# A change to a kernel

A Trainium2 kernel in raw Bass. Each change is traced through the code before it is run; then its result is given, and at the end why.

## The inputs

From the reference program:

~~~python
kernel_name = 'mk_prb_d2_jaxref_r8_40acb0'
~~~

The reference program's inputs, by name, type and shape:

~~~text
L0_attn_x: float32 [4, 512, 128]
L0_attn_W_disp: float32 [128, 256]
L0_attn_W_val: float32 [128, 128]
L0_attn_rel_pos_emb: float32 [64, 16]
L0_attn_W_strain: float32 [16, 16]
L0_attn_W_pos: float32 [16, 16]
L0_attn_W_bond: float32 [16, 1]
L0_attn_W_dmg: float32 [16, 16]
L0_attn_b_dmg: float32 [16]
L0_attn_W_dmg_out: float32 [16, 1]
L0_attn_b_dmg_out: float32 [1]
L0_attn_W_cproj: float32 [128, 128]
L0_ffn_scale: float32 [128]
L0_ffn_gate_w: float32 [16, 128]
L0_ffn_gate_b: float32 [16]
L0_ffn_mlp1_w: float32 [16, 256, 128]
L0_ffn_mlp1_b: float32 [16, 256]
L0_ffn_mlp2_w: float32 [16, 128, 128]
L0_ffn_mlp2_b: float32 [16, 128]
L1_attn_w_qkv: float32 [128, 384]
L1_attn_w_out: float32 [128, 128]
L1_ffn_rw1: float32 [128, 512]
L1_ffn_rb1: float32 [512]
L1_ffn_rw2: float32 [512, 8]
L1_ffn_rb2: float32 [8]
L1_ffn_W1: float32 [8, 128, 512]
L1_ffn_b1: float32 [8, 512]
L1_ffn_W2: float32 [8, 512, 128]
L1_ffn_b2: float32 [8, 128]
~~~

## The kernel

This version passes the check below. Parts that the changes do not touch are left out, as marked.

~~~python
from contextlib import ExitStack
import concourse.bass as bass
from concourse import mybir
F32 = mybir.dt.float32
F32R = mybir.dt.float32r
I32 = mybir.dt.int32
U32 = mybir.dt.uint32
BF16 = mybir.dt.bfloat16
ALU = mybir.AluOpType
ACT = mybir.ActivationFunctionType
AX = mybir.AxisListType
P = 128
B, T, C = 4, 512, 128
NT = T // P
TT = B * NT
H0, BD, HS = 16, 16, 8
WIN = 64
G = 2
HG = H0 // G
PAD = WIN - 1
TP = PAD + T + 1
JQ = WIN // 4
NG = 8
ORDER = (1, 0, 2, 3)
E0, K0, I0 = 16, 4, 128
LIMIT, ALPHA = 7.0, 1.702
H1, HD = 16, 8
HQ = 4
# ... lines 29 to 33 left out
ROWS = 4 * GROUPS * P
# ... lines 35 to 38 left out
RING = 4
WIDE = 3
BLK = 32
SPAN = BLK + WIN - 1
# ... lines 43 to 55 stand in the diff
SCALE1 = float(C) ** -0.5
# ... lines 57 to 63 left out
def chain_of(engine, count):
    def link(instruction):
        engine.wait_ge(count.sem, count.inc(instruction))
# ... lines 67 to 81 stand in the diff
    ctx = ExitStack()
    with ctx:
        def sb(name, shape, dt=F32, where=ctx):
            return where.enter_context(nc.sbuf_tensor(name, shape, dt))
# ... lines 86 to 89 left out
        ident = sb("ident", [P, P])
# ... lines 91 to 101 left out
        with ExitStack() as l0:
            first_layer(nc, t_in, l0, sb, psum, sem, ident, ACC, nhalf, stats, mv, rstd, carried)
# ... lines 104 to 136 left out
def first_layer(nc, t_in, l0, sb, psum, sem, ident, ACC, nhalf, stats, mv, rstd, carried):
    x = t_in["L0_attn_x"].rearrange("b t c -> (b t) c").rearrange("(n p) c -> p n c", p=P)
    attT, wcp, route, b2r, d_zero, _ = carried
    xnT = sb("xnT", [P, B, TP], F32, l0)
    rows = sb("rows", [P, TT, XROW], F32, l0)
# ... lines 142 to 151 left out
    goali = sb("goali", [P, NTILE0], U32, l0)
# ... lines 153 to 158 left out
    index = sb("index", [E0, 32], F32, l0)
# ... lines 160 to 162 left out
    wad = sb("wad", [P, G, 2, P], F32, l0)
    PT = sb("PT", [P, WIN], F32, l0)
    lred = sb("lred", [P, 2, 4, 32], F32, l0)
    mz = sb("mz", [P, JQ, WIN], F32, l0)
    bdmg = sb("bdmg", [P, 1], F32, l0)
    bdo = sb("bdo", [P, 1], F32, l0)
    wval = sb("wval", [P, C], F32, l0)
    lones = sb("lones", [P, 4, 32], F32, l0)
# ... lines 171 to 176 stand in the diff
    d_attn_w, d_gate_w, d_mlp_w = sem("d_attn_w"), sem("d_gate_w"), sem("d_mlp_w")
    xs = nc.dram_tensor("xs", [ROWS, C], F32, kind="Internal").ap()
    carried[-1].append(xs)
    band = nc.dram_tensor("band", [NT, P, 32 * P], F32, kind="Internal").ap()
    xs0 = nc.dram_tensor("xs0", [ROWS0, XROW], F32, kind="Internal").ap()
# ... lines 182 to 198 stand in the diff
        wcol = sb("wcol", [P, 2], F32, su)
        wblk = sb("wblk", [P, 2, HG, BD], F32, su)
        rel = sb("rel", [WIN, BD], F32, su)
        relT = sb("relT", [BD, WIN], F32, su)
# ... lines 203 to 209 left out
        bpart = sb("bpart", [P, 4, P], BF16, su)
# ... lines 211 to 217 stand in the diff
        eq = sb("eq", [P, TT, E0], F32, su)
# ... lines 219 to 224 stand in the diff
        xn_ready, tf_ready = sem("xn_ready"), sem("tf_ready")
# ... lines 226 to 229 left out
        def _(sp):
            for b in range(B):
                sp.dma_start(X[:, NT * b:NT * b + NT, :], x[:, NT * b:NT * b + NT, :]).then_inc(d_x[b], 16)
            with nc.allow_non_contiguous_dma(reason="small weights"):
                sp.dma_start(w1r[:], dram_rows(t_in["L0_ffn_mlp1_w"], 0, [[2 * C, I0], [2 * I0 * C, E0], [1, C]])).then_inc(d_mlp_w, 16)
                sp.dma_start(w2r[:], t_in["L0_ffn_mlp2_w"].rearrange("e h i -> h e i")).then_inc(d_mlp_w, 16)
                sp.dma_start(wval[:], t_in["L0_attn_W_val"]).then_inc(d_small, 16)
                for half in range(2):
                    sp.dma_start(wcp[64 * half:64 * half + 64, :, :],
                                 t_in["L0_attn_W_cproj"].rearrange("(g r) n -> r g n", g=G)).then_inc(d_small, 16)
                sp.dma_start(b2r[:], t_in["L0_ffn_mlp2_b"]).then_inc(d_small, 16)
            sp.wait_ge(small_pool, 3)
            zeros = Z[:, ZQ:JQ, :].rearrange("p q t -> p (q t)")
            flat = xs0.rearrange("(p n) c -> p (n c)", p=P)
# ... lines 244 to 249 stand in the diff
            sp.wait_ge(mlp_sb, 8)
            sp.dma_start(w2d.rearrange("e p c -> p e c"), w2T[:]).then_inc(d_small, 16)
        @block.gpsimd
        def _(pool):
            link = chain_of(pool, s_pool)
            link(pool.memset(ident[:], 0.0))
            pool.affine_select(out=ident[:], in_=ident[:], compare_op=ALU.not_equal, fill=1.0, base=0,
                               pattern=[[-1, P]], channel_multiplier=1).then_inc(small_pool, 1)
            link(pool.memset(nhalf[:], -0.5))
            link(pool.memset(ones8[:], 1.0))
            link(pool.affine_select(out=mask8[:], in_=ones8[:], compare_op=ALU.is_ge, fill=0.0, base=0,
# ... lines 261 to 266 stand in the diff
                                    base=-PAD, pattern=[[1, WIN]], channel_multiplier=1))
# ... lines 268 to 280 left out
            pool.tensor_copy(mt2[:], mt[:].rearrange("t (q j) -> t q j", j=4).unsqueeze(2).to_broadcast([WIN, JQ, 32, 4])
                             ).then_inc(small_pool, 1)
# ... lines 283 to 422 left out
        def _(pe):
            def rows(b):
# ... lines 425 to 487 left out
            pe.wait_ge(small_pool, 4)
# ... lines 489 to 496 left out
    items_reduced, banks_free = sem("items_reduced"), sem("banks_free")
    strain_ready, gelu_done, th_ready = sem("strain_ready"), sem("gelu_done"), sem("th_ready")
    tok_turned, tok_moved, h_ready, xg_ready, sig_ready, s_ready, y_ready, y_used = (
        sem(n) for n in ("moe_turned", "moe_moved", "h_ready", "xg_ready", "sig_ready", "s_ready", "y_ready", "y_used"))
    d_scatter, d_w2, goals_ready = sem("d_scatter0"), sem("d_w2_"), sem("goals_ready")
    d_xl, d_ys, d_w1 = ([sem(f"{what}_{n}_") for n in range(2)] for what in ("d_xl", "d_ys", "d_w1"))
    d_yg = (d_parts, d_w2)
# ... lines 504 to 507 left out
    d_in = [[sem(f"d_band_in{k}_{half}") for half in range(2)] for k in range(NT)]
    band_pe, band_act, band_dve, vw_pe, vw_sb, nd_pe, rc_ready, att_ready = (
        sem(n) for n in ("band_pe", "band_act", "band_dve", "vw_pe", "vw_sb", "nd_pe", "rc_ready", "att_ready"))
    wide_zero, side_pe, side_sb = sem("wide_zero"), sem("side_pe"), sem("side_sb")
# ... lines 512 to 518 stand in the diff
            a = ACC[:, t, :]
            ins = v.scalar_tensor_tensor(out=a, in0=yg[k % 2][:, t, :], scalar=gates0[:, k, t:t + 1], in1=a, op0=ALU.mult, op1=ALU.add)
        ins.then_inc(added, 1)
    def gate_values(pool):
        link = chain_of(pool, s_pool)
        for k in range(K0):
            link(pool.tensor_tensor(gt, key, top[:, :, k:k + 1].to_broadcast([P, TT, E0]), ALU.subtract))
            link(pool.tensor_scalar(gt, gt, 0.0, 1.0, ALU.is_equal, ALU.mult))
            link(pool.tensor_tensor(gt, gt, route[:], ALU.mult))
# ... lines 528 to 533 stand in the diff
            w2s = sb(f"w2s{g}", [P, 4, C], F32, lp)
# ... lines 535 to 543 stand in the diff
                since = attT[0:E0, 0, 1, 2 * I0:2 * I0 + 2 * NTILE0].rearrange("p (n t) -> p n t", n=2)
                own = attT[0:E0, 0, 1, 2 * I0 + 2 * NTILE0:2 * I0 + 3 * NTILE0]
            rest = ring[:, RING - 1, 0]
            halves = ring[:, RING - 1, 1].bitcast(BF16)
            third = rest.rearrange("p b t -> p (b t)").bitcast(BF16)[:, 0:B * T].rearrange("p (b t) -> p b t", b=B)
            parts = (halves[:, :, 0:T], halves[:, :, T:2 * T], third)
            LG = psum(f"LG{g}", [P, 2, 2, T], lp)
            SD = psum(f"SD{g}", [P, 2, T], lp)
            PH = psum(f"PH{g}", [P, T], lp)
            PY = psum(f"PY{g}", [P, 4, C], lp)
            block = lp.enter_context(nc.Block())
# ... lines 555 to 561 stand in the diff
                    if n >= 2:
                        sp.wait_ge(tok_turned, n - 1)
                        sp.wait_ge(goals_ready, n - 1)
                    sp.dma_start(xl[:, n % 2], xs0[4 * P * n:4 * P * n + 4 * P, :].rearrange("(n p) c -> p n c", p=P)).then_inc(d_xl[n % 2], 16)
                def weights1(n):
                    if n >= 2:
                        sp.wait_ge(h_ready, n - 1)
                    for a in range(4):
                        e = sp.value_load(owneri[0:1, 4 * n + a:4 * n + a + 1], min_val=0, max_val=E0 - 1)
                        sp.dma_start(w1s[:, n % 2, a, :], w1d[bass.ds(e, 1), :, :].rearrange("o p i -> p (o i)")).then_inc(d_w1[n % 2], 16)
                def weights2(n):
                    if n:
                        sp.wait_ge(y_ready, n)
# ... lines 575 to 586 stand in the diff
                                     zeros.rearrange("p q t -> p (q t)").rearrange("p (g r) -> p g r", g=NG)).then_inc(d_zero, 16)
                    flat = xs.rearrange("(p n) c -> p (n c)", p=P)
                    span = GROUPS * 4 * C // 4
                    for i in range(4):
# ... lines 591 to 619 stand in the diff
                def goals(n):
                    pool.wait_ge(d_xl[n % 2], 16 * (n // 2 + 1))
                    slots, pairs = xl[:, n % 2, :, C:C + K0], xl[:, n % 2, :, C + K0:XROW]
# ... lines 623 to 625 left out
                    link(pool.tensor_tensor(match[:, :, 0:2], match[:, :, 0:2], match[:, :, 2:4], ALU.add))
# ... lines 627 to 649 stand in the diff
                                                    bounds_check=ROWS0 - 1, oob_is_err=True).then_inc(d_scatter, 16)
                goals(groups[0])
                for n in groups:
# ... lines 653 to 668 stand in the diff
                    if it > 7:
                        return
# ... lines 671 to 677 stand in the diff
                    v.wait_ge(th_ready, Q0 + q + 1)
                    t0 = first_step(4 * q)
                    zq = Z[:, q, t0:T]
# ... lines 681 to 723 left out
                def move_out(n):
                    if n is not None:
                        v.wait_ge(y_ready, n + 1)
                        if n >= 2:
                            v.wait_ge(d_ys[n % 2], 64 * (n // 2))
# ... lines 729 to 735 stand in the diff
                    item(5, it)
                    move_out(before)
# ... lines 738 to 747 left out
                    move_out(A)
# ... lines 749 to 770 stand in the diff
                glu_out(moe_groups(g, 7)[1])
                move_out(moe_groups(g, 7)[1])
                logits(1, 15)
            @block.scalar
            def _(act):
                def gelu(n, it):
# ... lines 777 to 779 left out
                        return
# ... lines 781 to 787 stand in the diff
                    f = 2 * pe_item(g, it, n)
                    tiles = ring[:, slot, 0, :, t0:T]
                    act.wait_ge(sd_ready, f + 1)
                    act.activation(ring[:, slot, 1, 0:2, t0:T], SD[:, :, t0:T], ACT.Gelu).then_inc(sd_taken, 1)
                    act.activation(tiles, tiles, ACT.Gelu)
                    act.wait_ge(sd_ready, f + 2)
                    act.activation(ring[:, slot, 1, 2:4, t0:T], SD[:, :, t0:T], ACT.Gelu).then_inc(gelu_done, 1)
# ... lines 795 to 801 stand in the diff
                                   bias=bdo[:, 0:1], scale=0.5).then_inc(th_ready, 1)
                def sig(n):
                    if n is not None:
                        act.wait_ge(xg_ready, n + 1)
                        act.activation(t2[:], xg[:], ACT.Tanh, scale=ALPHA / 2).then_inc(sig_ready, 1)
                def body(it):
# ... lines 808 to 816 left out
                    gelu(8, it)
# ... lines 818 to 826 stand in the diff
                    body(it)
            @block.tensor
            def _(pe):
                def reduce(n, it):
# ... lines 831 to 835 left out
                    slot, par, t0 = n % RING, q % 2, first_step(j)
                    if n % 4 == 0:
                        pe.wait_ge(banks_free, Q0 + q + 1)
                    pe.wait_ge(gelu_done, N0 + j + 1)
                    for s in range(2):
                        for b in range(B):
                            mm = pe.matmul(LG[32 * b:32 * b + 32, par, s, t0:T], lred[:, s, n % 4, :], ring[:, slot, s, b, t0:T],
                                           start=(n % 4 == 0), stop=(n % 4 == 3))
                    mm.then_inc(items_reduced, 1)
# ... lines 845 to 863 stand in the diff
                                      start=True, stop=False)
                    for i in range(2):
                        for q in range(4):
                            mm = pe.matmul(SD[32 * q:32 * q + 32, i, t0:T], eyes[0:96, 4, :], DS[0:96, q, 2 * half + i, PAD + t0:PAD + T],
                                           start=False, stop=True)
                    mm.then_inc(sd_ready, 1)
                def count():
# ... lines 871 to 884 left out
                def tables():
                    pe.wait_ge(small_dve, 7)
                    pe.matmul(PYf[:, 2 * P:2 * P + NTILE0], b1r[:, 0:2 * I0:2], own[:], start=True, stop=True)
                    pe.matmul(PYf[0:32, 3 * P:3 * P + NTILE0], index[:], own[:], start=True, stop=True).then_inc(small_pe, 1)
# ... lines 889 to 902 left out
                def expert_out(n):
                    if n is not None:
                        pe.wait_ge(s_ready, n + 1)
                        pe.wait_ge(d_w2, 64 * (n + 1))
                        pe.wait_ge(y_used, n)
                        for a in range(4):
                            mm = pe.matmul(PY[:, a, :], xg[:, P * a:P * a + P], w2s[:, a, :], start=True, stop=True)
                        mm.then_inc(y_ready, 1)
                def body(it):
                    A, B_ = moe_groups(g, it)
# ... lines 913 to 919 stand in the diff
                    strain(5, it, 0)
                    turn(B_)
                    strain(5, it, 1)
# ... lines 923 to 934 left out
                    strain(10, it, 0)
                    strain(10, it, 1)
                if g == 0:
# ... lines 938 to 953 stand in the diff
            rc = Z[:, 0, 0:2 * P].rearrange("p (a t) -> p a t", a=2)
            ZT = psum(f"ZT{g}", [P, JQ, P], sm)
            WB = psum(f"WB{g}", [P, 4, 4, P], sm)
            block = sm.enter_context(nc.Block())
            M0 = NT * g
# ... lines 959 to 962 left out
            def parts_of(k):
                return ((0, HALF), (HALF, NG)) if k == 0 else ((0, NG),)
            def scored(k):
# ... lines 966 to 971 stand in the diff
                if k == 0 and part == 0 or 0 < k < NT - 1:
                    return d_out[k], 16 * (g + 1)
                return d_out[NT - 1], 32 * g + (32 if k else 16)
# ... lines 975 to 979 left out
            def read(engine, k, half, only=None):
                engine.wait_ge(wide_zero, (WIDE + 1) * g + min(k, WIDE - 1) + 1)
                if k >= WIDE:
                    engine.wait_ge(band_pe, 8 * (M0 + k - WIDE + 1))
                for part, (f, l) in enumerate(parts_of(k)):
                    if only not in (None, part):
                        continue
                    engine.wait_ge(*written(k, part))
# ... lines 988 to 1003 stand in the diff
                def write(k):
                    for part, (f, l) in enumerate(parts_of(k)):
# ... lines 1006 to 1011 stand in the diff
# ... lines 1012 to 1015 left out
                if g == G - 1:
                    for k in range(2):
# ... lines 1018 to 1023 stand in the diff
                v.tensor_tensor(zh, zh, mz[:], ALU.add).then_inc(zm_ready, 1)
                def weigh(k):
                    m, par = M0 + k, k % 2
# ... lines 1027 to 1030 left out
                    for f, l in parts_of(k):
                        v.tensor_reduce(mx[:, par, 4 * f:4 * l], zt[:, 4 * f:4 * l], AX.XY, ALU.max).then_inc(mx_ready, 1)
                        v.wait_ge(mx_ready, 5 * g + (k + 1 if k else f // HALF) + 1)
                        v.tensor_tensor(diffs[par][:, 4 * f:4 * l], zt[:, 4 * f:4 * l],
                                        mx[:, par, 4 * f:4 * l].unsqueeze(2).unsqueeze(3).to_broadcast([P, 4 * (l - f), JQ, 4]),
                                        ALU.subtract).then_inc(zs_ready, 1)
                def turn(k):
                    if k == 0:
                        v.wait_ge(ex_ready, 5 * g + 5)
                    for i in range(1, 8, 2):
                        v.wait_ge(band_pe, 8 * (M0 + k) + i + 1)
                        v.tensor_copy(wtT[:, 4 * i:4 * i + 4, :], turned(i)).then_inc(band_dve, 1)
# ... lines 1043 to 1048 left out
                def bias(i):
                    v.wait_ge(side_pe, 2 * i + 2)
                    a = ACC[:, NT * i:NT * i + NT, :]
                    v.tensor_tensor(a, a, WB[:, 2], ALU.add).then_inc(side_sb, 1)
                for k in range(NT):
                    weigh(k)
                if g == G - 1:
                    for k in range(2):
                        add_rows(v, k, 0)
# ... lines 1058 to 1063 stand in the diff
                        bias(k)
# ... lines 1065 to 1069 left out
            def _(act):
                def weigh(k):
                    if k >= 2:
                        for part in range(len(parts_of(k - 2))):
                            act.wait_ge(*written(k - 2, part))
                    for f, l in parts_of(k):
                        act.wait_ge(zs_ready, 5 * g + (k + 1 if k else f // HALF) + 1)
                        act.activation(zs[:, k % 2, f:l].rearrange("p g s n -> p g n s"),
                                       diffs[k % 2].rearrange("p (g n) q j -> p g n (q j)", n=4)[:, f:l], ACT.Exp).then_inc(ex_ready, 1)
# ... lines 1079 to 1085 stand in the diff
                def values(k):
                    m, par = M0 + k, k % 2
# ... lines 1088 to 1094 left out
                def turn(k):
                    if k == 0:
                        act.wait_ge(ex_ready, 5 * g + 5)
                    for i in range(0, 8, 2):
                        act.wait_ge(band_pe, 8 * (M0 + k) + i + 1)
                        act.copy(wtT[:, 4 * i:4 * i + 4, :], turned(i)).then_inc(band_act, 1)
# ... lines 1101 to 1104 left out
                act.wait_ge(wide_zero, (WIDE + 1) * (g + 1))
# ... lines 1106 to 1115 stand in the diff
                    m, ti = M0 + k, ORDER[k]
# ... lines 1117 to 1120 left out
                    for q in range(JQ):
                        mm = pe.transpose(scored(k)[:, q, :], Z[:, q, P * ti:P * ti + P], ident[:])
                    mm.then_inc(zt_ready, 1)
# ... lines 1124 to 1130 stand in the diff
                    for n in range(NT):
                        t = NT * (i // 2) + n
                        if i % 2 == 0:
                            mm = pe.transpose(WB[0:E0, 2, n, :], route[:, t, :], ident[:])
                        else:
                            mm = pe.matmul(WB[:, 2, n, :], rtT[:, n, :], b2r[:], start=True, stop=True)
                    mm.then_inc(side_pe, 1)
# ... lines 1138 to 1145 left out
                def turn(k):
                    m, par = M0 + k, k % WIDE
                    for i in range(8):
                        for part, (f, l) in enumerate(parts_of(k)):
                            if i == f:
                                for half in range(2):
                                    pe.wait_ge(*landed(k, part, half))
                        before = max(4 * m + i // 2 - 1, 0)
# ... lines 1154 to 1160 stand in the diff
                    pe.wait_ge(band_act, 4 * m + 4)
# ... lines 1162 to 1186 left out
                values(0)
# ... lines 1188 to 1201 stand in the diff
    attT, wcp, route, b2r, d_zero, (xs,) = carried
    ys = nc.dram_tensor("ys", [ROWS, C], F32, kind="Internal").ap()
# ... lines 1204 to 1247 left out
    with ExitStack() as su:
# ... lines 1249 to 1275 left out
        def _(pool):
# ... lines 1277 to 1295 left out
            def rows(lo, hi, dst):
# ... lines 1297 to 1372 left out
    KS = sb("KS", [P, 2, HQ, T], F32R, l1)
    QS = sb("QS", [P, 2, HQ, T], F32R, l1)
# ... lines 1375 to 1386 left out
    yo = sb("yo", [P, 2, 4, C], F32, l1)
# ... lines 1388 to 1437 left out
    for s in range(STAGES):
        for n in range(steps[s]):
            both = len(fronts[s]) > 0 and len(backs[s]) > 0
            for k, tasks in ((0, fronts[s]), (1, backs[s])):
                if n < len(tasks):
                    slot = k if both else n % 2
                    if k == 0 and s == 1 and n % 2 and n < START_STEP - 1:
                        slot = 3
# ... lines 1446 to 1463 left out
    def hi_of(b, name):
        slot = slot_of(b, name)
        return hi[slot if slot < 2 else int(name[1])]
    def pairs_of(b, name):
        slot = slot_of(b, name)
        return SS[:, slot, :, :] if slot < 2 else PHh[:].rearrange("p n a t -> p n (a t)")
    def bank_of(b, name):
        slot = slot_of(b, name)
# ... lines 1472 to 1520 left out
    def _(sp):
# ... lines 1522 to 1525 left out
        def store(n):
            sp.wait_ge(y_out, n + 1)
            sp.dma_start(ys[4 * P * n:4 * P * n + 4 * P, :].rearrange("(n p) c -> p n c", p=P), yo[:, n % 2, :, :]).then_inc(d_yo[n % 2], 16)
# ... lines 1529 to 1543 left out
        for kind, n in pieces:
# ... lines 1545 to 1554 left out
        for half in range(2):
# ... lines 1556 to 1560 left out
    def _(pool):
# ... lines 1562 to 1570 left out
        def ranks():
            pool.wait_ge(gate_ready, 1)
            before, tot = counts[:, 0], counts[:, 1]
# ... lines 1574 to 1609 left out
        def slots(k):
# ... lines 1611 to 1615 left out
        def scatter(k):
            for t in range(TT):
                pool.indirect_dma_start(xs[:, :], bass.IndirectOffsetOnAxis(ap=sloti[:, k, t:t + 1], axis=0), XN[:, t, :], None,
                                        bounds_check=ROWS - 1, oob_is_err=True).then_inc(d_scatter, 16)
# ... lines 1620 to 2123 left out
~~~

## The check

Each version is built for the chip and then run in the instruction-level simulator with its race detector on. The run must end, and the outputs must be finite and agree with the reference within bounds. A version can fail by a data race, a semaphore race, a deadlock, NaN or inf, wrong values, a read of memory that it has not written, or a refusal by the build. The simulator fills memory that was never written with NaN and refuses most reads of bytes that still belong to an earlier tile. The race detector takes semaphore waits and drains, with what follows from them, as order. Queue order serves between TensorE's matmuls and transposes, except in the row-tile case below; on another engine it does not order a compute instruction's write after an earlier compute instruction's read, whatever the distance. It also counts as data races, when nothing orders them, two engines on one PSUM bank and 32-partition quadrant, reads included; two matmuls from different row tiles of one tiling mode into one bank and quadrant; and two Pool instructions in which different Q7 cores both read or both write the same 16 partitions, the cores being counted from each operand's start partition. A wait on an engine's compute instruction covers its earlier compute instructions. Most reads of SBUF or PSUM bytes last written under another tensor's name are refused, padding included.

## Change 1, to the kernel above

~~~diff
--- before.py
+++ after.py
@@ -43,13 +43,13 @@
 PE_ITEMS = (1, 2, 4, 5, 7)
 FIRST_PE_ITEMS = (4, 5, 7)
 NPE = len(PE_ITEMS)
-LOOP_PE = 7 * NPE + len(FIRST_PE_ITEMS)
 TILES0 = B * T * K0 // P + E0 - 1
 GROUPS0 = -(-TILES0 // 4)
 NTILE0 = 4 * GROUPS0
 ROWS0 = NTILE0 * P
 ZQ = 12
-MOE_ITS = ((5, 6, 7), (0, 1, 2, 3, 4, 5, 6))
+MOE = ({5: (None, 0), 6: (1, 2), 7: (3, 4)},
+       {**{it: (5 + 2 * it, 6 + 2 * it) for it in range(7)}, 7: (19, None)})
 XROW = C + 2 * K0
 PAIRS0 = B * T * K0
 XZ = -(-NTILE0 * XROW // 2048)
@@ -67,15 +67,13 @@
     return link
 def first_step(j):
     return WIN - 4 - 4 * (j // 4)
-def pe_items(it):
-    return PE_ITEMS if it else FIRST_PE_ITEMS
+def pe_items(g, it):
+    return PE_ITEMS if g or it else FIRST_PE_ITEMS
 def pe_item(g, it, n):
-    return LOOP_PE * g + (NPE * it - NPE + len(FIRST_PE_ITEMS) if it else 0) + pe_items(it).index(n)
+    before = NPE * (8 * g + it) - (NPE - len(FIRST_PE_ITEMS) if g or it else 0)
+    return before + pe_items(g, it).index(n)
 def moe_groups(g, it):
-    if it not in MOE_ITS[g]:
-        return None, None
-    first = 2 * (len(MOE_ITS[0]) * g + MOE_ITS[g].index(it))
-    return first, first + 1
+    return MOE[g].get(it, (None, None))
 def dram_rows(tensor, offset, dims):
     return bass.AP(tensor=tensor.tensor, offset=tensor.offset + offset, ap=dims)
 def build(nc, t_in, out):
@@ -171,6 +169,9 @@
     eyes = sb("eyes", [P, 5, 32], BF16, l0)
     AD = sb("AD", [P, 2, B, TP], F32, l0)
     Z = sb("Z", [P, JQ, T], F32, l0)
+    DSf = sb("DSf", [P, 2 * B * TP], F32, l0)
+    DS = DSf[:].bitcast(BF16).rearrange("p (q b t) -> p q b t", q=4, b=B)
+    yo = rows[:].rearrange("p t x -> p (t x)")[:, 0:8 * C].rearrange("p (a n c) -> p a n c", a=2, n=4)
     d_x = [sem(f"d_x{b}") for b in range(B)]
     ad_pe, ad_sb, d_parts, parts_act, parts_dve = (
         sem(n) for n in ("ad_pe", "ad_sb", "d_parts", "parts_act", "parts_dve"))
@@ -182,17 +183,38 @@
     ys0 = nc.dram_tensor("ys0", [PAIRS0 + ROWS0, C], F32, kind="Internal").ap()
     w1d = nc.dram_tensor("w1d", [E0, P, I0], F32, kind="Internal").ap()
     w2d = nc.dram_tensor("w2d", [E0, P, C], F32, kind="Internal").ap()
+    onesd = nc.dram_tensor("onesd", [3, 4 * B * TP], BF16, kind="Internal").ap()
     d_xs0, d_small = sem("d_xs0"), sem("d_small")
     small_pe, small_act, small_dve, small_pool = sem("small_pe"), sem("small_act"), sem("small_dve"), sem("small_pool")
     s_pool, s_dve = Count(sem("su_pool")), Count(sem("su_dve"))
+    def ones_rows(sp):
+        sp.dma_start(DS[96:99].rearrange("p q b t -> p (q b t)"), onesd[:]).then_inc(d_parts, 16)
+    def clear_edges(pool):
+        pool.memset(DS[0:96, :, :, 0:PAD], 0.0)
+        pool.memset(DS[0:96, :, :, PAD + T:TP], 0.0).then_inc(small_pool, 1)
+    def send_parts(sp, g, parts):
+        sp.wait_ge(small_pool, 5 + g)
+        for n, ready, count in ((0, parts_act, 1), (1, parts_act, 2), (2, parts_dve, 2)):
+            sp.wait_ge(ready, 2 * g + count)
+            for q in range(4):
+                sp.dma_start(DS[32 * n:32 * n + 32, q, :, PAD:PAD + T], parts[n][32 * q:32 * q + 32]).then_inc(d_parts, 16)
+    def strained(v, tile, j, s):
+        t0 = first_step(j)
+        extra = bdmg[:, 0:1] if s else PT[:, j:j + 1]
+        return v.scalar_tensor_tensor(out=tile[:, s, :, t0:T], in0=AD[:, s, :, j + t0:j + T], scalar=extra,
+                                      in1=AD[:, s, :, PAD + t0:PAD + T], op0=ALU.add, op1=ALU.subtract)
+    def store(pool, n):
+        pool.wait_ge(y_used, n + 1)
+        for a in range(4):
+            pool.indirect_dma_start(ys0[:, :], bass.IndirectOffsetOnAxis(ap=goali[:, 4 * n + a:4 * n + a + 1], axis=0), yo[:, n % 2, a, :],
+                                    None, bounds_check=PAIRS0 + ROWS0 - 1, oob_is_err=True).then_inc(d_ys[n % 2], 16)
     with ExitStack() as su:
-        w1T = sb("w1T", [P, E0, I0], F32, su)
-        w2T = sb("w2T", [P, E0, C], F32, su)
         tT = sb("tT", [P, B, T], F32, su)
         X = sb("X", [P, TT, C], F32, su)
         XN = sb("XN", [P, TT, C], F32, su)
         w1r = sb("w1r", [P, E0, C], F32, su)
         w2r = sb("w2r", [P, E0, C], F32, su)
+        mt2 = sb("mt2", [WIN, JQ, 32, 4], F32, su)
         wdisp = sb("wdisp", [P, G, P], F32, su)
         wdispT = sb("wdispT", [P, G, P], F32, su)
         wrep = sb("wrep", [P, 2, BD], F32, su)
@@ -211,7 +233,6 @@
         mask8 = sb("mask8", [P, HG], F32, su)
         ones8 = sb("ones8", [P, HG], F32, su)
         mt = sb("mt", [WIN, WIN], F32, su)
-        mt2 = sb("mt2", [WIN, JQ, 32, 4], F32, su)
         norms = sb("norms", [P, B, 2, NT], F32, su)
         gsc = sb("gsc", [P, TT, E0], F32, su)
         m8 = sb("m8", [P, TT, 8], F32, su)
@@ -219,6 +240,10 @@
         c0 = sb("c0", [P, TT, E0], F32, su)
         c1 = sb("c1", [P, TT, E0], F32, su)
         small = sb("small", [P, 2, TT], F32, su)
+        onesb = sb("onesb", [P, 3 * 4 * B * TP // P], BF16, su)
+        beyond_ring = sb("beyond_ring", [P, 464], F32, su)
+        w1T = sb("w1T", [P, E0, I0], F32, su)
+        w2T = sb("w2T", [P, E0, C], F32, su)
         S = [psum(f"su{i}", [P, 512], su) for i in range(8)]
         block = su.enter_context(nc.Block())
         mv_ready, norm_ready = sem("mv_ready"), sem("norm_ready")
@@ -244,6 +269,9 @@
             for i in range(XZ):
                 w = min(2048, NTILE0 * XROW - 2048 * i)
                 sp.dma_start(flat[:, 2048 * i:2048 * i + w], zeros[:, 0:w]).then_inc(d_xs0, 16)
+            sp.dma_start(onesd.rearrange("r n -> (r n)").rearrange("(p n) -> p n", p=P), onesb[:]).then_inc(d_xs0, 16)
+            sp.wait_ge(d_xs0, 16 * (XZ + 1))
+            ones_rows(sp)
             sp.wait_ge(d_small, 64)
             sp.wait_ge(mlp_sb, 4)
             sp.dma_start(w1d.rearrange("e p i -> p e i"), w1T[:]).then_inc(d_small, 16)
@@ -261,6 +289,7 @@
                                     pattern=[[-BD, HG]], channel_multiplier=1))
             pool.affine_select(out=mask8[:], in_=mask8[:], compare_op=ALU.is_ge, fill=0.0, base=BD - 1,
                                pattern=[[BD, HG]], channel_multiplier=-1).then_inc(small_pool, 1)
+            pool.memset(onesb[:], 1.0)
             pool.memset(Z[:, ZQ:JQ, :], 0.0).then_inc(small_pool, 1)
             pool.wait_ge(small_pool, 3)
             link(pool.affine_select(out=mt[:], in_=Z[0:WIN, ZQ, 0:WIN], compare_op=ALU.is_ge, fill=MASKED,
@@ -512,7 +541,7 @@
     def fetch(sp, k):
         sp.dma_start(yg[k % 2], ys0[B * T * k:B * T * k + B * T, :].rearrange("(n p) c -> p n c", p=P)).then_inc(d_yg[k % 2], 16)
     def add_rows(v, k, half):
-        v.wait_ge(d_yg[k % 2], (192 * G, 64 * GROUPS0)[k % 2] + 16 * (k // 2 + 1))
+        v.wait_ge(d_yg[k % 2], (208 * G, 64 * GROUPS0)[k % 2] + 16 * (k // 2 + 1))
         if k or half:
             v.wait_ge(added, 2 * k + half)
         for t in range(8 * half, 8 * half + 8):
@@ -528,6 +557,8 @@
             for w in (8, 4, 2):
                 link(pool.tensor_tensor(gt[:, :, 0:w], gt[:, :, 0:w], gt[:, :, w:2 * w], ALU.add))
             link(pool.tensor_tensor(gates0[:, k, :], gt[:, :, 0], gt[:, :, 1], ALU.add))
+    ring = sb("ring", [P, RING, 2, B, T], F32, l0)
+    slots = [ring[:, n].rearrange("p s b t -> p (s b t)") for n in range(RING)]
     for g in range(G):
         with ExitStack() as lp:
             w1s = sb(f"w1s{g}", [P, 2, 4, I0], F32, lp)
@@ -535,9 +566,6 @@
             xl = sb(f"xl{g}", [P, 2, 4, XROW], F32, lp)
             xsT, t2 = attT[:, G - 1, 0, :], attT[:, G - 1, 1, :]
             xg = sb(f"xg{g}", [P, T], F32, lp)
-            yo = sb(f"yo{g}", [P, 2, 4, C], F32, lp)
-            ring = sb(f"ring{g}", [P, RING, 2, B, T], F32, lp)
-            DS = sb(f"DS{g}", [P, 4, B, TP], BF16, lp)
             if g == 0:
                 tiles_m, tiles_n = attT[0:E0, 0, 0, 2 * P:3 * P], attT[0:E0, 0, 0, 3 * P:3 * P + NTILE0]
                 tiles, held = attT[0:E0, 0, 0, T - 1:T], attT[0:E0, 0, 0, T - 1 - TT:T - 1]
@@ -555,7 +583,7 @@
             N0 = g * WIN
             Q0 = g * JQ
             PYf = PY[:].rearrange("p n c -> p (n c)")
-            groups = [n for it in MOE_ITS[g] for n in moe_groups(g, it)]
+            groups = [n for it in sorted(MOE[g]) for n in MOE[g][it] if n is not None]
             @block.sync
             def _(sp):
                 def tokens(n):
@@ -575,12 +603,13 @@
                     for a in range(4):
                         e = sp.value_load(owneri[0:1, 4 * n + a:4 * n + a + 1], min_val=0, max_val=E0 - 1)
                         sp.dma_start(w2s[:, a, :], w2d[bass.ds(e, 1), :, :].rearrange("o p c -> p (o c)")).then_inc(d_w2, 16)
-                sp.wait_ge(small_pool, 5 + 2 * g)
-                for n, ready, count in ((0, parts_act, 1), (1, parts_act, 2), (2, parts_dve, 2)):
-                    sp.wait_ge(ready, 2 * g + count)
-                    for q in range(4):
-                        sp.dma_start(DS[32 * n:32 * n + 32, q, :, PAD:PAD + T], parts[n][32 * q:32 * q + 32]).then_inc(d_parts, 16)
+                first, end = groups[0], groups[-1] + 1
+                if g:
+                    tokens(first)
+                    tokens(first + 1)
+                    weights1(first)
                 if g == 0:
+                    send_parts(sp, 0, parts)
                     zeros = Z[:, ZQ:JQ, :]
                     for par in range(NT):
                         sp.dma_start(band[par].rearrange("p (g r) -> p g r", g=NG)[:, :, 4 * WIN:],
@@ -591,29 +620,20 @@
                         sp.dma_start(flat[:, span * i:span * i + span], zeros.rearrange("p q t -> p (q t)")[:, 0:span]).then_inc(d_zero, 16)
                     sp.wait_ge(d_small, 96)
                     sp.wait_ge(small_dve, 8)
-                first, end = groups[0], groups[-1] + 1
-                weights1(first)
+                if g == 0:
+                    weights1(first)
                 weights1(first + 1)
                 weights2(first)
                 if g == 0:
                     sp.wait_ge(d_scatter, 16 * TT * K0)
-                tokens(first)
-                tokens(first + 1)
-                for n in range(first, end, 2):
-                    if n > first:
-                        weights2(n)
+                    tokens(first)
+                    tokens(first + 1)
+                for n in groups:
                     if n + 2 < end:
                         weights1(n + 2)
                         tokens(n + 2)
-                        weights1(n + 3)
-                    weights2(n + 1)
-                    if n + 2 < end:
-                        tokens(n + 3)
-                for n in range(2):
-                    sp.wait_ge(d_ys[n], 64 * (end // 2))
-                if g == G - 1:
-                    fetch(sp, 0)
-                    fetch(sp, 1)
+                    if n + 1 < end:
+                        weights2(n + 1)
             @block.gpsimd
             def _(pool):
                 link = chain_of(pool, s_pool)
@@ -627,23 +647,16 @@
                     link(pool.tensor_tensor(goal[:], match[:, :, 0], match[:, :, 1], ALU.add))
                     link(pool.tensor_tensor(goal[:], goal[:], spare[:, 4 * n:4 * n + 4], ALU.add))
                     pool.tensor_copy(goali[:, 4 * n:4 * n + 4], goal[:]).then_inc(goals_ready, 1)
-                def store(n):
-                    pool.wait_ge(y_used, n + 1)
-                    for a in range(4):
-                        pool.indirect_dma_start(ys0[:, :], bass.IndirectOffsetOnAxis(ap=goali[:, 4 * n + a:4 * n + a + 1], axis=0), yo[:, n % 2, a, :],
-                                                None, bounds_check=PAIRS0 + ROWS0 - 1, oob_is_err=True).then_inc(d_ys[n % 2], 16)
                 if g == 0:
                     pool.sem_inc(items_reduced, RING)
                     pool.sem_inc(banks_free, 2)
-                pool.memset(DS[0:96, :, :, 0:PAD], 0.0)
-                pool.memset(DS[0:96, :, :, PAD + T:TP], 0.0).then_inc(small_pool, 1)
-                pool.memset(DS[96:99], 1.0).then_inc(small_pool, 1)
-                pool.wait_ge(small_pool, 6 + 2 * g)
+                    clear_edges(pool)
+                pool.wait_ge(small_pool, 5 + g)
                 for q in range(JQ - 1 if g else ZQ):
                     pool.memset(Z[:, q, 0:first_step(4 * q)], 0.0)
                 if g == 0:
                     pool.wait_ge(small_dve, 6)
-                    pool.wait_ge(d_xs0, 16 * XZ)
+                    pool.wait_ge(d_xs0, 16 * (XZ + 1))
                     for t in range(TT):
                         for k in range(K0):
                             pool.indirect_dma_start(xs0[:, :], bass.IndirectOffsetOnAxis(ap=sloti[:, t, k:k + 1], axis=0), rows[:, t, :], None,
@@ -653,16 +666,13 @@
                     if n < groups[-1]:
                         goals(n + 1)
                     pool.wait_ge(goals_ready, n + 1)
-                    store(n)
+                    if g or n < groups[-1]:
+                        store(pool, n)
             @block.vector
             def _(v):
                 link = chain_of(v, s_dve)
                 def strain(n, j, s):
-                    slot, t0 = n % RING, first_step(j)
-                    extra = bdmg[:, 0:1] if s else PT[:, j:j + 1]
-                    return v.scalar_tensor_tensor(out=ring[:, slot, s, :, t0:T], in0=AD[:, s, :, j + t0:j + T],
-                                                  scalar=extra, in1=AD[:, s, :, PAD + t0:PAD + T],
-                                                  op0=ALU.add, op1=ALU.subtract)
+                    return strained(v, ring[:, n % RING], j, s)
                 def item(n, it):
                     if n >= 8:
                         n, it = n - 8, it + 1
@@ -671,7 +681,7 @@
                     j = 8 * it + n
                     v.wait_ge(items_reduced, N0 + j + 1)
                     ins = strain(n, j, 0)
-                    if n not in pe_items(it):
+                    if n not in pe_items(g, it):
                         ins = strain(n, j, 1)
                     ins.then_inc(strain_ready, 1)
                 def logits(par, q):
@@ -729,7 +739,7 @@
                         v.tensor_copy(yo[:, n % 2], PY[:]).then_inc(y_used, 1)
                 def body(it):
                     A, B_ = moe_groups(g, it)
-                    before = moe_groups(g, it - 1)[1]
+                    before = moe_groups(g, it - 1)[1] if it else None
                     move_in(A)
                     glu_out(before)
                     item(4, it)
@@ -749,22 +759,21 @@
                     logits(0, 2 * it)
                     item(10, it)
                     item(11, it)
-                v.wait_ge(items_reduced, N0 + 1)
-                strain(0, 0, 0)
-                v.wait_ge(parts_act, 2 * g + 1)
-                v.tensor_tensor(rest, AD[:, 1, :, PAD:PAD + T], parts[0], ALU.subtract).then_inc(parts_dve, 1)
                 if g == 0:
+                    v.wait_ge(items_reduced, 1)
+                    strain(0, 0, 0)
+                    v.wait_ge(parts_act, 1)
+                    v.tensor_tensor(rest, AD[:, 1, :, PAD:PAD + T], parts[0], ALU.subtract).then_inc(parts_dve, 1)
                     expert_tiles()
-                strain(0, 0, 1).then_inc(strain_ready, 1)
-                if g == 0:
+                    strain(0, 0, 1).then_inc(strain_ready, 1)
                     token_slots()
-                v.wait_ge(parts_act, 2 * g + 2)
-                v.tensor_tensor(parts[2], rest, parts[1], ALU.subtract).then_inc(parts_dve, 1)
+                    v.wait_ge(parts_act, 2)
+                    v.tensor_tensor(parts[2], rest, parts[1], ALU.subtract).then_inc(parts_dve, 1)
                 item(1, 0)
                 if g == 0:
                     tile_tables()
                 item(2, 0)
-                v.wait_ge(d_parts, 192 * (g + 1))
+                v.wait_ge(d_parts, 208 * (g + 1))
                 item(3, 0)
                 for it in range(8):
                     body(it)
@@ -781,7 +790,7 @@
                     j, slot = 8 * it + n, n % RING
                     t0 = first_step(j)
                     act.wait_ge(strain_ready, N0 + j + 1)
-                    if n not in pe_items(it):
+                    if n not in pe_items(g, it):
                         tiles = ring[:, slot, :, :, t0:T]
                         act.activation(tiles, tiles, ACT.Gelu).then_inc(gelu_done, 1)
                         return
@@ -795,7 +804,7 @@
                 def tanh(par, q):
                     act.wait_ge(items_reduced, RING + N0 + 4 * q + 4)
                     if (g, q) == (0, ZQ):
-                        act.wait_ge(d_xs0, 16 * XZ)
+                        act.wait_ge(d_xs0, 16 * (XZ + 1))
                         act.wait_ge(d_zero, 128)
                     t0 = first_step(4 * q)
                     act.activation(Z[:, q, t0:T], LG[:, par, 1, t0:T], ACT.Tanh,
@@ -818,9 +827,10 @@
                     gelu(9, it)
                     sig(B_)
                     tanh(1, 2 * it + 1)
-                act.copy(parts[0], AD[:, 1, :, PAD:PAD + T]).then_inc(parts_act, 1)
-                act.wait_ge(parts_dve, 2 * g + 1)
-                act.copy(parts[1], rest).then_inc(parts_act, 1)
+                if g == 0:
+                    act.copy(parts[0], AD[:, 1, :, PAD:PAD + T]).then_inc(parts_act, 1)
+                    act.wait_ge(parts_dve, 1)
+                    act.copy(parts[1], rest).then_inc(parts_act, 1)
                 gelu(0, 0)
                 gelu(1, 0)
                 for it in range(8):
@@ -845,19 +855,19 @@
                 def strain(n, it, half):
                     if n >= 8:
                         n, it = n - 8, it + 1
-                    if it > 7 or n not in pe_items(it):
+                    if it > 7 or n not in pe_items(g, it):
                         return
                     j = 8 * it + n
                     t0 = first_step(j)
                     if half:
                         pe.wait_ge(sd_taken, pe_item(g, it, n) + 1)
-                    elif n != pe_items(it)[0]:
-                        pe.wait_ge(gelu_done, N0 + 8 * it + pe_items(it)[pe_items(it).index(n) - 1] + 1)
+                    elif n != pe_items(g, it)[0]:
+                        pe.wait_ge(gelu_done, N0 + 8 * it + pe_items(g, it)[pe_items(g, it).index(n) - 1] + 1)
                     elif it:
                         pe.wait_ge(gelu_done, N0 + 8 * it - 8 + PE_ITEMS[-1] + 1)
-                    if n == FIRST_PE_ITEMS[0] and it == 0 and half == 0:
-                        pe.wait_ge(small_pool, 6 + 2 * g)
-                        pe.wait_ge(d_parts, 192 * (g + 1))
+                    if n == pe_items(g, 0)[0] and it == 0 and half == 0:
+                        pe.wait_ge(small_pool, 5 + g)
+                        pe.wait_ge(d_parts, 208 * (g + 1))
                     for i in range(2):
                         for q in range(4):
                             pe.matmul(SD[32 * q:32 * q + 32, i, t0:T], eyes[0:99, q, :], DS[0:99, q, 2 * half + i, j + t0:j + T],
@@ -913,7 +923,7 @@
                     reduce(1, it)
                     hidden(A)
                     strain(4, it, 0)
-                    expert_out(moe_groups(g, it - 1)[1])
+                    expert_out(moe_groups(g, it - 1)[1] if it else None)
                     reduce(2, it)
                     strain(4, it, 1)
                     reduce(3, it)
@@ -938,16 +948,24 @@
                     count()
                     starts()
                     tables()
+                strain(1, 0, 0)
+                strain(1, 0, 1)
                 reduce(0, 0)
                 turn(moe_groups(g, 0)[0])
+                strain(2, 0, 0)
+                strain(2, 0, 1)
                 for it in range(8):
                     body(it)
                 expert_out(moe_groups(g, 7)[1])
         with ExitStack() as sm:
-            vp = sb(f"vp{g}", [P, 2, 8, HG, 32], F32, sm)
-            zs = sb(f"zs{g}", [P, 2, NG, WIN, 4], F32, sm)
+            wide = [flat.rearrange("p (g r n) -> p g r n", g=NG, r=P) for flat in (slots[1], DSf[:, 0:NG * P * 4], slots[0])]
+            vp = slots[2].rearrange("p (a n h e) -> p a n h e", a=2, n=8, h=HG)
+            zs = slots[3].rearrange("p (a g s n) -> p a g s n", a=2, g=NG, s=WIN)
+            rest = ring[:, 3, 0]
+            halves = ring[:, 3, 1].bitcast(BF16)
+            third = rest.rearrange("p b t -> p (b t)").bitcast(BF16)[:, 0:B * T].rearrange("p (b t) -> p b t", b=B)
+            parts = (halves[:, :, 0:T], halves[:, :, T:2 * T], third)
             rtT = chosen_key[0:E0].rearrange("p a t e -> p (a t e)").rearrange("p (n t) -> p n t", n=NT)
-            wide = sb(f"wide{g}", [P, WIDE, NG, P, 4], F32, sm)
             wtT = sb(f"wtT{g}", [P, 32, P], F32, sm)
             diffs = [wtT[:, 16 * n:16 * n + 16, :].rearrange("p a t -> p (a t)").rearrange("p (n q j) -> p n q j", n=32, j=4) for n in range(2)]
             mx = sb(f"mx{g}", [P, 2, 32], F32, sm)
@@ -966,6 +984,8 @@
                 return WF if k % 2 else ZT[:]
             def turned(i):
                 return banks[i % 4]
+            def sides(k):
+                return (((0,), (1, 2, 3)), ((4,), ()), ((5,), (6,)), ((7,), ()))[k] if g == 0 else ((2 * k,), (2 * k + 1,))
             def summed(k):
                 return ZT[:, 8:12, :] if k % 2 else WB[:, 3]
             def written(k, part):
@@ -988,16 +1008,20 @@
                     for s0 in range(0, 64, BLK):
                         r0 = 64 * half + s0
                         rows = dram_rows(band, (k * P + r0) * 32 * P + 4 * P * f, [[32 * P - 4, BLK], [4 * P, l - f], [1, 4 * SPAN]])
-                        engine.dma_start(wide[r0:r0 + BLK, k % WIDE, f:l, s0:s0 + SPAN, :].rearrange("r g s n -> r g (s n)"), rows
+                        engine.dma_start(wide[k % WIDE][r0:r0 + BLK, f:l, s0:s0 + SPAN, :].rearrange("r g s n -> r g (s n)"), rows
                                          ).then_inc(landed(k, part, half)[0], 16)
             @block.gpsimd
             def _(pool):
+                if g == 0:
+                    store(pool, MOE[0][7][1])
                 for n in range(WIDE):
-                    pool.memset(wide[:, n], 0.0).then_inc(wide_zero, 1)
-                pool.memset(vp[:], 0.0).then_inc(wide_zero, 1)
+                    pool.memset(wide[n], 0.0).then_inc(wide_zero, 1)
+                pool.memset(vp, 0.0).then_inc(wide_zero, 1)
                 for k in range(NT):
                     read(pool, k, 1)
                 if g == 0:
+                    pool.wait_ge(band_pe, 8 * (M0 + 2))
+                    clear_edges(pool)
                     gate_values(pool)
             @block.sync
             def _(sp):
@@ -1006,6 +1030,11 @@
                         sp.wait_ge(ex_ready, 5 * g + (k + 2 if k else part + 1))
                         sp.dma_start(band[k].rearrange("p (g r) -> p g r", g=NG)[:, f:l, 0:4 * WIN],
                                      zs[:, k % 2, f:l].rearrange("p g s n -> p g (s n)")).then_inc(written(k, part)[0], 16)
+                if g == G - 1:
+                    for n in range(2):
+                        sp.wait_ge(d_ys[n], 32 * GROUPS0)
+                    fetch(sp, 0)
+                    fetch(sp, 1)
                 write(0)
                 read(sp, 0, 0, 0)
                 write(1)
@@ -1018,6 +1047,10 @@
                         sp.wait_ge(added, 2 * k + 2)
                         fetch(sp, k + 2)
                 read(sp, NT - 1, 0)
+                if g == 0:
+                    sp.wait_ge(band_pe, 8 * (M0 + 2))
+                    ones_rows(sp)
+                    send_parts(sp, 1, parts)
             @block.vector
             def _(v):
                 zh = Z[:, :, 0:WIN]
@@ -1058,6 +1091,16 @@
                         add_rows(v, k, 1)
                 for k in range(NT):
                     turn(k)
+                    if (g, k) == (0, 1):
+                        v.wait_ge(parts_act, 3)
+                        v.tensor_tensor(rest, AD[:, 1, :, PAD:PAD + T], parts[0], ALU.subtract).then_inc(parts_dve, 1)
+                    if (g, k) == (0, 2):
+                        v.wait_ge(parts_act, 4)
+                        v.tensor_tensor(parts[2], rest, parts[1], ALU.subtract).then_inc(parts_dve, 1)
+                    if (g, k) == (0, 3):
+                        strained(v, ring[:, 0], 0, 1)
+                        v.wait_ge(ad_sb, 16)
+                        strained(v, ring[:, 0], 0, 0).then_inc(strain_ready, 1)
                     divide(k)
                     if g == G - 1:
                         v.wait_ge(added, 2 * max(k, 1) + 2)
@@ -1079,7 +1122,7 @@
                 def side(i):
                     if g < G - 1:
                         act.wait_ge(ad_pe, 8 + i + 1)
-                        act.copy(AD[:, i // 4, i % 4, PAD:PAD + T], WB[:, 2].rearrange("p n t -> p (n t)")).then_inc(ad_sb, 1)
+                        act.copy(AD[:, 1 - i // 4, i % 4, PAD:PAD + T], WB[:, 2].rearrange("p n t -> p (n t)")).then_inc(ad_sb, 1)
                     elif i % 2 == 0:
                         act.wait_ge(side_pe, i + 1)
                         act.copy(rtT, WB[0:E0, 2]).then_inc(side_sb, 1)
@@ -1106,10 +1149,19 @@
                 values(0)
                 for k in range(NT):
                     turn(k)
-                    side(2 * k)
+                    for i in sides(k)[0]:
+                        side(i)
                     if k + 1 < NT:
                         values(k + 1)
-                    side(2 * k + 1)
+                    if (g, k) == (0, 1):
+                        act.wait_ge(ad_sb, 12)
+                        for n in (NT - 2, NT - 1):
+                            act.wait_ge(*written(n, 0))
+                        act.copy(parts[0], AD[:, 1, :, PAD:PAD + T]).then_inc(parts_act, 1)
+                        act.wait_ge(parts_dve, 3)
+                        act.copy(parts[1], rest).then_inc(parts_act, 1)
+                    for i in sides(k)[1]:
+                        side(i)
             @block.tensor
             def _(pe):
                 def weigh(k):
@@ -1124,7 +1176,7 @@
                 def side(i):
                     if g < G - 1:
                         pe.wait_ge(ad_sb, 8 + i)
-                        pe.matmul(WB[:, 2].rearrange("p n t -> p (n t)"), wad[:, 1, i // 4, :], xnT[:, i % 4, PAD:PAD + T],
+                        pe.matmul(WB[:, 2].rearrange("p n t -> p (n t)"), wad[:, 1, 1 - i // 4, :], xnT[:, i % 4, PAD:PAD + T],
                                   start=True, stop=True).then_inc(ad_pe, 1)
                         return
                     pe.wait_ge(side_sb, i)
@@ -1154,7 +1206,7 @@
                         if before:
                             pe.wait_ge(band_dve if i % 2 else band_act, before)
                         for n in range(4):
-                            mm = pe.transpose(turned(i)[:, n, :], wide[:, par, i, :, n], ident[:])
+                            mm = pe.transpose(turned(i)[:, n, :], wide[par][:, i, :, n], ident[:])
                         mm.then_inc(band_pe, 1)
                 def gather(k):
                     m, par = M0 + k, k % 2
@@ -1188,14 +1240,16 @@
                 pe.wait_ge(zs_ready, 5 * g + 5)
                 keep_busy(pe, ZT[:, 0, :], ident, 20)
                 for k in range(NT):
-                    if k == 1:
+                    if k == 1 and g == G - 1:
                         keep_busy(pe, ZT[:, 0, :], ident, 12)
                     turn(k)
-                    side(2 * k)
+                    for i in sides(k)[0]:
+                        side(i)
                     if k + 1 < NT:
                         values(k + 1)
                     gather(k)
-                    side(2 * k + 1)
+                    for i in sides(k)[1]:
+                        side(i)
                 if g == G - 1:
                     keep_busy(pe, ZT[:, 0, :], ident, 7)
 def second_layer(nc, t_in, out, l1, sb, psum, sem, ident, ACC, nhalf, stats, mv, rstd, carried):
~~~

### Trace

1. Hunks in order.
- Constants and helpers: `MOE` replaces `MOE_ITS`; `pe_items(g, it)`, `pe_item` and `moe_groups` are rewritten.
- Layer scope: `DSf` and `DS` persist, `yo` becomes a view of `rows`, `onesd` is new, and helpers `ones_rows`, `clear_edges`, `send_parts`, `strained` and `store` appear.
- Setup: tensors reordered, `onesb` and `beyond_ring` added, ones sent by DMA (`d_xs0`, `d_parts`).
- `ring` becomes persistent; `add_rows` uses 208.
- Loop block: sync order, stores, `small_pool` values and g=1 PE items 1 and 2 change; the g=1 start moves away.
- Band block: `wide`, `vp` and `zs` alias `ring` and `DSf`; AD halves are built in swapped order; parts and item 0 for g=1 are made there; `fetch` moves in.

2. Shapes. `DSf` has 2·4·576 = 4608 floats, so bf16 4·4·576 = 9216 fits exactly. A slot has 2·4·512 = 4096 floats. `wide[k]` needs 8·128·4 = 4096, `vp` 2·8·8·32 = 4096, `zs` 2·8·64·4 = 4096. `yo` needs 1024 floats of the 16·136 = 2176 in `rows`. `onesb` has 3·9216/128 = 216 per partition. All views match.

3. Indices. `pe_item` gives 0..2 for g=0, it=0, then 5·it−2+index, and 38 at g=1's first item; the old `LOOP_PE` was 35+3 = 38. Groups are 0..4 for g=0 and 5..19 for g=1, twenty in all; `GROUPS0` = ceil(79/4) = 20. At it=0 `before` is guarded, so g=1 does not wrap.

4. Can ring writes hit a setup DMA still in flight? The w1T/w2T stores are awaited only by `sp.wait_ge(d_small, 96)` in the loop. Ring occupies 65536 bytes from the start of that region. The tensors placed before w1T that are printed total 61176 bytes with `beyond_ring`, and the declarations on lines 203 to 209 and nearby are left out. Whether the sum reaches 65536 cannot be formed. The w1s, w2s and xl DMAs that follow ring are issued after the 96 wait, and xg follows their data. `onesb` is read by a DMA that SP awaits with `16 * (XZ + 1)`.

5. Space. If w1T begins at the ring end, setup needs 65536+16384+18432 = 100352 bytes with DSf. The old loop scope held 16640+65536+18432 = 100608. The new peak is no higher on that count.

6. `small_pool`: setup reaches 4, `clear_edges` makes 5, and the band block's makes 6. The waits `5 + g` match. The `onesb` memset precedes the Z memset that raises the count to 3, and SP waits for 3; that wait covers earlier Pool work.

7. `d_parts`: ones 16 + 12·16 = 208 per g. The g=1 total is 416, and `add_rows` waits 416+16. No increment of the second batch comes before the first batch's wait, since it sits in the later block. Full counts are awaited.

8. `yo` over `rows`: does `move_out(0)` overwrite rows still being scattered? SP waits `d_scatter, 16 * TT * K0` before `tokens(first)`; the expert chain (`xl`, turn, hidden, `s_ready`, `y_ready`) follows that load. Ordered. `move_out(6)` waits d_ys[0] ≥ 192, meaning stores 0, 2 and 4. Store 4 is issued first thing in band block 0 with `y_used` at 5, and `goals(4)` ran at n=3. The final wait is 32·20 = 640, which is ten stores of 64 per parity.

9. SP order, g=1: tokens 5 and 6 wait tok_turned and goals_ready 4 and 5; weights1(5) and (6) wait h_ready 4 and 5; weights2(5) waits y_ready 5. All come from g=0. At n=5: weights1(7) needs h_ready 6, tokens(7) goals_ready 6, weights2(6) y_ready 6; group 5 needs none of them. At n=6, weights2(7) needs y_ready 7, which follows `hidden(7)`, already supplied. Last trip n=19 issues nothing. No cycle appears in the printed order; parts of PE, ACT and DVE bodies are unseen.

10. Band block aliases: k=0 and k=3 use slot 1, k=1 uses DSf, k=2 slot 0. The read for k=3 waits `band_pe` 8. Does clearing DS race with turn(1)? Pool and SP both wait `band_pe, 8 * (M0 + 2)` = 16, exactly the end of turn(1). The ones and edges are disjoint, and parts go after `small_pool` 6.

11. Parts over `zs` in slot 3. `rest` covers parity 0 and `halves` parity 1. The band stores k=2 and k=3 read them; ACT waits `written(2, 0)` and `written(3, 0)` (d_out[3] ≥ 32, both increments). DVE's write of `rest` follows `parts_act` 3, so it inherits that order. Then `parts_dve` 3, `parts_act` 4, `parts_dve` 4; `send_parts` waits 3, 4, 4. Slot 3 is next written by `item(3, 0)` behind `d_parts` 416.

12. AD swap: side i reads `wad[:, 1, 1 - i // 4, :]` and writes `AD[:, 1 - i // 4, i % 4]`, consistent. `sides` covers 0..7 once. Sides 0..3 bring ad_sb to 12 before ACT's parts. PE side(i) waits 8+i and ACT 8+i+1, alternating on WB bank 2. ACT side(3) precedes its turn(1), whose band_act PE needs; PE side(3) also precedes turn(1). ACT waits for `parts_dve` 3 after values(2); DVE reaches it after turn(1), needing no later ACT work visible here.

13. Item 0 of g=1: after DVE's turn(3), `band_pe` is 32, so slot 0 (finished at 24) is free. s=1 reads AD half 1, ordered through `parts_act` 3; s=0 waits ad_sb 16, reached by side(7) after turn(3). `strain_ready` becomes 65, what gelu(0,0) awaits.

14. PE items 1 and 2 at g=1. strain(1,0,0) waits parts; its second half waits sd_taken 39. ACT's gelu(1) needs strain_ready 66, given by `item(1, 0)` with items_reduced ≥ 66, and 68 stands already. strain(2,0,0) waits gelu_done 66, covering the second SD read. strain(2,0,1) needs gelu(2), whose strain_ready 67 needs items_reduced 67. For g=0 these calls return. item(4) needs 69, from `reduce(0, 0)` issued before.

15. `fetch` in band block 1 waits both `d_ys` at 640. The location of `yg` is left out; the move makes it later, behind the block boundary. Names `ring`, `DSf` and `rows` remain the same tensors for every alias, so no stale owner arises.

16. Weighing: no fault follows from printed lines. The riskiest new access is parts written over `zs`, closed by `act.wait_ge(*written(n, 0))`, then DS refilled over `wide[1]`, closed by the `band_pe` 16 wait. Residual doubt is the unseen setup sizes around `beyond_ring` and unseen engine bodies. The version is expected to pass.

Verdict before the run: it passes the check (chance of passing: 77 in 100).

### Result

The version passed the check. It also gave the right result on a Trainium2 chip.

## Why change 1 passed

A near version read memory that it had not written, or went out of bounds:

~~~text
RuntimeError: Attempt to read data for sbuf tensor ring1 (id: 90) accessed memory that's potentially conflicting with
  - wide0 (line 83, 
~~~

From that version to this one (the hunks that bear on the fault; one other is left out):

~~~diff
--- before.py
+++ after.py
@@ -558,7 +558,8 @@
                 link(pool.tensor_tensor(gt[:, :, 0:w], gt[:, :, 0:w], gt[:, :, w:2 * w], ALU.add))
             link(pool.tensor_tensor(gates0[:, k, :], gt[:, :, 0], gt[:, :, 1], ALU.add))
+    ring = sb("ring", [P, RING, 2, B, T], F32, l0)
+    slots = [ring[:, n].rearrange("p s b t -> p (s b t)") for n in range(RING)]
     for g in range(G):
         with ExitStack() as lp:
-            ring = sb(f"ring{g}", [P, RING, 2, B, T], F32, lp)
             w1s = sb(f"w1s{g}", [P, 2, 4, I0], F32, lp)
             w2s = sb(f"w2s{g}", [P, 4, C], F32, lp)
@@ -958,12 +959,10 @@
                 expert_out(moe_groups(g, 7)[1])
         with ExitStack() as sm:
-            two = sb(f"wide{g}", [P, 2, NG, P, 4], F32, sm)
-            wide = (two[:, 1], DSf[:, 0:NG * P * 4].rearrange("p (g r n) -> p g r n", g=NG, r=P), two[:, 0])
-            vp = sb(f"vp{g}", [P, 2, 8, HG, 32], F32, sm)
-            zs = sb(f"zs{g}", [P, 2, NG, WIN, 4], F32, sm)
-            first_item = two[:, 0].rearrange("p g r n -> p (g r n)").rearrange("p (s b t) -> p s b t", s=2, b=B)
-            rest = zs[:, 0].rearrange("p g s n -> p (g s n)").rearrange("p (b t) -> p b t", b=B)
-            halves = zs[:, 1].rearrange("p g s n -> p (g s n)").bitcast(BF16).rearrange("p (b t) -> p b t", b=B)
-            third = zs[:, 0].rearrange("p g s n -> p (g s n)").bitcast(BF16)[:, 0:B * T].rearrange("p (b t) -> p b t", b=B)
+            wide = [flat.rearrange("p (g r n) -> p g r n", g=NG, r=P) for flat in (slots[1], DSf[:, 0:NG * P * 4], slots[0])]
+            vp = slots[2].rearrange("p (a n h e) -> p a n h e", a=2, n=8, h=HG)
+            zs = slots[3].rearrange("p (a g s n) -> p a g s n", a=2, g=NG, s=WIN)
+            rest = ring[:, 3, 0]
+            halves = ring[:, 3, 1].bitcast(BF16)
+            third = rest.rearrange("p b t -> p (b t)").bitcast(BF16)[:, 0:B * T].rearrange("p (b t) -> p b t", b=B)
             parts = (halves[:, :, 0:T], halves[:, :, T:2 * T], third)
             rtT = chosen_key[0:E0].rearrange("p a t e -> p (a t e)").rearrange("p (n t) -> p n t", n=NT)
@@ -1100,7 +1099,7 @@
                         v.tensor_tensor(parts[2], rest, parts[1], ALU.subtract).then_inc(parts_dve, 1)
                     if (g, k) == (0, 3):
-                        strained(v, first_item, 0, 1)
+                        strained(v, ring[:, 0], 0, 1)
                         v.wait_ge(ad_sb, 16)
-                        strained(v, first_item, 0, 0).then_inc(strain_ready, 1)
+                        strained(v, ring[:, 0], 0, 0).then_inc(strain_ready, 1)
                     divide(k)
                     if g == G - 1:
~~~

In the band block at g=0, Vector now builds item 0 of g=1: `strained(v, ring[:, 0], 0, 0).then_inc(strain_ready, 1)`. The next loop block does not rebuild it, because `strain(0, 0, 0)` stands under `if g == 0:`. `gelu(0, 0)` therefore reads values written one block earlier.

The order is sound. That increment is the 65th of `strain_ready`, and `gelu` waits for `N0 + j + 1` = 65. Slot 0 last held `wide[2]`, whose transposes end at `band_pe` 24, while Vector's `turn(3)` has waited for 32. The name decides the rest. `ring = sb("ring", [P, RING, 2, B, T], F32, l0)` keeps one tensor across both blocks, and `vp`, `zs` and two of the three `wide` buffers are views of it; `wide[1]` is a view of `DSf`.

The near version wrote the item through `first_item`, a view of `wide0`, and read it through a fresh `ring1`. Its message says that a read of `ring1` met memory conflicting with `wide0`. The reading instruction is not named; likely it is the first Gelu. The rule comes from the check: most reads of bytes last written under another tensor's name are refused. The differing lines replace both names by `ring`.

The trace in hindsight. The forecast was right. Step 15 decided it: "Names `ring`, `DSf` and `rows` remain the same tensors for every alias" closes exactly the near version's fault, though in one line, and step 16 ranked other accesses as riskier. Step 13 gives the matching order, with `band_pe` 32 and `strain_ready` 65.

The counts hold on recounting, among them 61176 bytes, `d_parts` 208 and 416, and `d_ys` 640.

Step 5 compares only the new setup with the old loop block. It leaves out the new band block, where `ring`, `DSf`, `wtT` and `mx` alone take 65536+18432+16384+256 = 100608 bytes, so its remark on the peak is incomplete; the build accepted the size. Step 4 could not place `w1T` against the end of `ring`, since declarations are left out. Steps 9 and 12 rested partly on unseen engine bodies. The simulator pass closes those doubts for the check; the chip run separately gave the right result, which shows no harm there but does not prove that every order is safe.

To carry over. When a change prepares data in one block for a later block to read, check besides the semaphore counts that writer and reader use the same tensor, not two scoped tensors that happen to share an address.
